# A change to a kernel

A Trainium2 kernel in Tile. Each change is traced through the code before it is run; then its result is given, and at the end why.

## The inputs

From the reference program:

~~~python
kernel_name = 'mk_hybrid_d2_jaxref_r8_0173d2'
~~~

The reference program's inputs, by name, type and shape:

~~~text
L0_attn_a_u: float32 [8, 512, 128]
L0_attn_a_a_params: float32 [64]
L0_attn_a_B_w: float32 [128, 128]
L0_attn_a_C_w: float32 [128, 128]
L0_attn_a_D: float32 [128]
L0_attn_b_Wq: float32 [4, 128, 128]
L0_attn_b_bq: float32 [4, 128]
L0_attn_b_Wk: float32 [4, 128, 128]
L0_attn_b_bk: float32 [4, 128]
L0_attn_b_Wv: float32 [4, 128, 128]
L0_attn_b_bv: float32 [4, 128]
L0_attn_b_Wo: float32 [4, 128, 128]
L0_attn_b_bo: float32 [4, 128]
L0_attn_b_W1: float32 [4, 128, 512]
L0_attn_b_b1: float32 [4, 512]
L0_attn_b_W2: float32 [4, 512, 128]
L0_attn_b_b2: float32 [4, 128]
L0_attn_b_ln1_s: float32 [4, 128]
L0_attn_b_ln1_b: float32 [4, 128]
L0_attn_b_ln2_s: float32 [4, 128]
L0_attn_b_ln2_b: float32 [4, 128]
L0_attn_b_lnf_s: float32 [128]
L0_attn_b_lnf_b: float32 [128]
L0_ffn_W1: float32 [512, 128]
L0_ffn_b1: float32 [512]
L0_ffn_W2: float32 [128, 512]
L0_ffn_b2: float32 [128]
L0_ffn_scale: float32 []
L1_attn_a_ln1_g: float32 [128]
L1_attn_a_ln1_b: float32 [128]
L1_attn_a_Wqkv: float32 [128, 384]
L1_attn_a_bqkv: float32 [384]
L1_attn_a_Wo: float32 [128, 128]
L1_attn_a_bo: float32 [128]
L1_attn_a_ln2_g: float32 [128]
L1_attn_a_ln2_b: float32 [128]
L1_attn_a_W1: float32 [128, 512]
L1_attn_a_b1: float32 [512]
L1_attn_a_W2: float32 [512, 128]
L1_attn_a_b2: float32 [128]
L1_attn_b_up_w: float32 [256, 128]
L1_attn_b_gate_w: float32 [256, 128]
L1_attn_b_conv_w: float32 [256, 4]
L1_attn_b_conv_b: float32 [256]
L1_attn_b_q_w: float32 [64, 256]
L1_attn_b_k_w: float32 [64, 256]
L1_attn_b_g_w: float32 [64, 256]
L1_attn_b_g_b: float32 [64]
L1_attn_b_tau_w: float32 [64, 256]
L1_attn_b_tau_b: float32 [64]
L1_attn_b_ig_w1: float32 [16, 256]
L1_attn_b_ig_w2: float32 [256, 16]
L1_attn_b_ig_b2: float32 [256]
L1_attn_b_residual_weight: float32 [256]
L1_attn_b_norm_weight: float32 [256]
L1_attn_b_down_w: float32 [128, 256]
L1_ffn_norm_scale: float32 [128]
L1_ffn_w_router: float32 [8, 128]
L1_ffn_w_up: float32 [8, 704, 128]
L1_ffn_w_down: float32 [8, 128, 352]
~~~

## The kernel

This version passes the check below. Parts that the changes do not touch are left out, as marked.

~~~python
import itertools
import math
from contextlib import ExitStack, contextmanager
import numpy as np
import concourse.bass as bass
import concourse.tile as tile
from concourse import mybir
from concourse._compat import with_exitstack
F32 = mybir.dt.float32
I32 = mybir.dt.int32
AF = mybir.ActivationFunctionType
ALU = mybir.AluOpType
AX = mybir.AxisListType
PSUM = bass.MemoryType.PSUM
SYNC = mybir.DependencyInfo(mybir.DependencyClass.Sync, mybir.DependencyReason.DATA)
P = 128
B = 8
S = 512
D = 128
NT = S // P
HALVES = 2
ATTENTION_BOUND = 60.0
TILES = (2 * B * S // HALVES + 8 * (P - 1)) // P
def braid(steps, width=2, lag=4):
    steps, live = iter(steps), []
# ... lines 26 to 32 left out
        for one in list(live):
# ... lines 34 to 38 left out
def in_program_order(tc):
    block = tc.nc.cur_bb
    first = len(block.bb.instructions)
# ... lines 42 to 45 left out
    for i in block.bb.instructions[first:]:
        if i.engine in engines:
            if i.engine in last:
                tc.add_manual_dep(i, last[i.engine], ORDER, reason="the order in which it is written")
# ... lines 50 to 52 left out
        out, group = [], None
# ... lines 54 to 64 left out
    left, right = (parse(side) for side in pattern.split("->"))
    assert left[0] == right[0] == ["p"]
    left, right = left[1:], right[1:]
    dims = {}
    for group, n in zip(left, a.shape, strict=True):
# ... lines 70 to 77 left out
    def __init__(self, shape, real=None, banks=None, name=""):
        self.shape, self.real, self.banks, self.name = shape, real, banks, name
        self.uses = []
        self.ops, self.by_op = [], {}
        self.bank = None
class Ref:
    def __init__(self, place, steps=(), rows=None, idx=None):
        self.place, self.steps = place, steps
        self.rows = rows or (0, place.shape[0])
        self.idx = np.arange(math.prod(place.shape[1:])).reshape(place.shape[1:]) if idx is None else idx
# ... lines 88 to 90 left out
    def _then(self, step, rows=None, idx=None):
        return Ref(self.place, self.steps + (step,), rows or self.rows, self.idx if idx is None else idx)
    def __getitem__(self, key):
        key = key if isinstance(key, tuple) else (key,)
        a, b, step = key[0].indices(self.rows[1] - self.rows[0])
        assert step == 1
        rows = (self.rows[0] + a, self.rows[0] + b)
        idx = self.idx[key[1:]] if len(key) > 1 else self.idx
        return self._then(lambda ap: ap[key], rows, idx)
    def rearrange(self, pattern, **sizes):
        return self._then(lambda ap: ap.rearrange(pattern, **sizes), None, numpy_rearrange(self.idx, pattern, sizes))
    def to_broadcast(self, shape):
        return self._then(lambda ap: ap.to_broadcast(shape), None, np.broadcast_to(self.idx, shape[1:]))
    def real(self):
        ap = self.place.real
        for step in self.steps:
            ap = step(ap)
        return ap
    def span(self):
        return self.rows[0], self.rows[1], int(self.idx.min()), int(self.idx.max()) + 1
def shaped(ref, shape):
    if len(shape) == 2:
        return ref.rearrange("p (a b) -> p a b", b=shape[1])
    if len(shape) == 3:
# ... lines 115 to 121 stand in the diff
    def __getattr__(self, method):
        return lambda *args, **kw: self.flow.either((self.engine, method, args, kw))
BIG = 1e9
# ... lines 125 to 131 stand in the diff
        AF.Exp: "e", AF.Tanh: "eg", AF.Gelu: "g", AF.Silu: "s", AF.Sigmoid: "m", AF.Ln: "l",
    }
    def __init__(self, tc):
        self.tc, self.nc = tc, tc.nc
        self.ops, self.by_op = [], {}
        self.thread, self.age, self.worked = None, 0.0, {None: 0.0}
        for engine in ("tensor", "vector", "scalar", "gpsimd", "sync"):
            setattr(self, engine, Face(self, engine))
    def turn(self, thread, age):
        self.thread, self.age = thread, age
        self.worked.setdefault(thread, 0.0)
    def have(self, tile):
        return Ref(Place(list(tile.shape), tile))
    def ps(self, shape, banks="a"):
        n = math.prod(shape[1:])
        ref = Ref(Place([P, 512], banks=banks))
        return shaped(ref[0 : shape[0], 0:n], shape[1:])
    def either(self, *ways):
        _, _, args, kw = ways[0]
        outs = [args[0] if args else kw["out"]] + ([kw["accum_out"]] if "accum_out" in kw else [])
        ins = [v for _, _, a, k in ways for v in (*a[1:], *k.values()) if isinstance(v, Ref) and not any(v is o for o in outs)]
        def emit(engine, method, args, kw):
            real = lambda v: v.real() if isinstance(v, Ref) else v
            host = getattr(self.nc, engine)
            return lambda: getattr(host, method)(*[real(v) for v in args], **{n: real(v) for n, v in kw.items()})
# ... lines 157 to 159 left out
    def several(self, engine, cost, calls):
        outs = [args[0] for _, args, _ in calls]
        ins = [v for _, args, kw in calls for v in (*args[1:], *kw.values()) if isinstance(v, Ref)]
        host = getattr(self.nc, engine)
        def emit():
            real = lambda v: v.real() if isinstance(v, Ref) else v
            for method, args, kw in calls:
                getattr(host, method)(*[real(v) for v in args], **{n: real(v) for n, v in kw.items()})
        return self.op([(engine, cost, emit, None)], ins, outs)
    def op(self, ways, ins=(), outs=(), after=(), lag=None):
        o = Op()
        o.n, o.ways, o.rank = len(self.ops), ways, self.age + self.worked[self.thread]
        o.thread = self.thread
        if ways[0][0] == "tensor":
            self.worked[self.thread] += ways[0][1]
        o.succs, o.ready, o.end, o.groups, o.lag = [], {}, None, [], lag
        preds = set(a.n for a in after)
        for refs, write in ((ins, False), (outs, True)):
            for r in refs:
# ... lines 179 to 181 left out
                p0, p1, lo, hi = span = r.span()
                keep = []
# ... lines 184 to 198 left out
        o.preds = preds
        self.ops.append(o)
        return o
    def dma(self, out, in_, pick=lambda ap: ap, cost=0.65, lag=2.2, **more):
        def emit():
# ... lines 204 to 216 stand in the diff
        return fields
    def table(self, engine, args, kw):
        if engine != "scalar":
            return None
        return next((self.SETS[v] for v in (*args, *kw.values()) if isinstance(v, AF) and v in self.SETS), None)
    def cost(self, engine, method, args, kw):
# ... lines 223 to 225 left out
        if engine == "tensor":
# ... lines 227 to 229 left out
            lhs = args[1] if len(args) > 1 else kw["lhsT"]
            rows = lhs.shape[0]
            cost = max(0.2235, n * 0.001675)
# ... lines 233 to 258 stand in the diff
        ops = self.ops
        for o in ops:
            o.left = len(o.preds)
            for p in o.preds:
# ... lines 263 to 268 left out
        free = {e: 0.0 for e in ("tensor", "vector", "scalar", "gpsimd", "sync")}
# ... lines 270 to 296 left out
        while len(order) < len(ops):
            best, claims = None, []
            for e, some in cands.items():
                pick = None
                for o, way in some:
# ... lines 302 to 308 stand in the diff
                        start += self.LEAN
                    key = (start, o.rank, o.n)
                    if pick is None or key < pick[0]:
# ... lines 312 to 344 left out
            waiting = [x.rank for some in cands.values() for x, _ in some]
# ... lines 346 to 351 left out
        first = min(o.n for o in place.ops)
# ... lines 353 to 367 left out
    def emit(self, tiles):
        with in_program_order(self.tc):
            for o, _ in self.order:
                for place in self._groups(o):
                    place.real = tiles[place.bank]
                o.emit()
class Net:
    def __init__(self, ctx, tc, drams, offsets):
        self.tc, self.nc = tc, tc.nc
        self.drams, self.offsets = drams, offsets
        self.const = ctx.enter_context(tc.tile_pool(name="const", bufs=1))
        self.bufs = {}
        self.turn = 0
        self.turn_of = 0
        self.x = self.const.tile([P, B * NT, D], F32, name="x")
        self.packs = {}
    @contextmanager
    def banks(self, **bufs):
        before = self.bufs
        with self.tc.tile_pool(name="psum", bufs=2, space=PSUM, reuse_waits="tile") as self.psum:
# ... lines 388 to 390 left out
    def ps(self, shape, tag="a"):
        tag = tag if tag in self.bufs else "a"
        return self.psum.tile(shape, F32, tag=tag, name=f"ps_{tag}", bufs=self.bufs[tag])
    def load(self, name, pool=None, queue=None, parts=1, rows=None):
        dram = self.drams[name]
# ... lines 396 to 399 left out
        step = -(-n // parts)
        for at in range(0, n, step):
            (queue or self.nc.sync).dma_start(t[:, at : at + step], dram[:, at : at + step])
        fields = {}
        for key, (at, shape) in self.offsets[name].items():
# ... lines 405 to 423 left out
    def norm(self, src, dst, n=NT, split=False):
        self.norm_end(src, dst, self.norm_start(src, n), split)
    def norm_start(self, src, n=NT):
        nc = self.nc
        st = self.small.tile([P, n, 6], F32, name="ln_st")
        mv = self.small.tile([P, n, 2], F32, name="ln_mv")
        rs = self.small.tile([P, n], F32, name="ln_rs")
# ... lines 431 to 435 left out
    def norm_end(self, src, dst, found, split=False):
        nc = self.nc
        mv, rs = found
# ... lines 439 to 451 left out
    def flip(self, src, dst, scale=None, bias=None, tag="b"):
        nc = self.nc
        pt = self.ps([P, NT, P], tag)
        for t in range(NT):
            nc.tensor.transpose(pt[:, t, :], src[:, t, :], self.ident)
        flat = pt.rearrange("p t d -> p (t d)")
# ... lines 458 to 483 left out
    py = k.ps([P, NT, D], "c")
# ... lines 485 to 490 left out
def project(k, at, w, bias=None, tag="c"):
    nc = k.nc
    py = k.ps([P, NT, D], tag)
# ... lines 494 to 499 left out
    def __init__(self, base):
        self.base, self.words, self.at = base, base.shape[1], 0
    def take(self, *shape, at=None):
        n = math.prod(shape)
        at = self.at if at is None else at
        assert at + n <= self.words, (at, n, self.words)
        self.at = max(self.at, at + n)
        return shaped(self.base[:, at : at + n], shape)
class LnBits:
    def __init__(self, lane):
        self.st, self.mv = lane.take(NT, 6), lane.take(NT, 2)
        self.rs, self.nm = lane.take(NT), lane.take(NT)
def f_stats(k, f, src, bits):
    for t in range(NT):
        f.vector.bn_stats(bits.st[:, t, :], src[:, t, :])
        f.vector.bn_aggr(bits.mv[:, t, :], bits.st[:, t, :])
    f.gpsimd.tensor_scalar(bits.rs, bits.mv[:, :, 1], 1e-5, None, ALU.add)
    f.gpsimd.tensor_tensor(bits.rs, bits.rs, k.mhalf[:, :NT], ALU.pow)
    f.vector.scalar_tensor_tensor(bits.nm, bits.mv[:, :, 0], -1.0, bits.rs, ALU.mult, ALU.mult)
def f_normal(k, f, src, dst, bits, first=0, by=None):
    rs, nm = by or (bits.rs, bits.nm)
# ... lines 521 to 529 left out
    pt = f.ps([P, NT, P])
# ... lines 531 to 534 left out
    WORDS = 3968
    def __init__(self, base):
        self.lane = lane = Lane(base)
        self.xe, self.hn, self.ht = lane.take(NT, D), lane.take(NT, D), lane.take(S)
        at = lane.at
        self.km, self.kp = lane.take(NT, D), lane.take(NT, D)
        self.qm, self.qp = lane.take(S), lane.take(S)
        self.g = lane.take(4, S, at=at)
        self.gs, self.kv = lane.take(D), lane.take(D + 16)
        self.att, self.at = lane.take(S, at=at), lane.take(NT, D, at=at + 512)
        self.den = lane.take(NT, 16)
        self.bits = LnBits(lane)
# ... lines 547 to 582 left out
    xe, hn, ht, bits = n.xe, n.hn, n.ht, n.bits
    f_stats(k, f, x, bits)
    f_normal(k, f, x, n.at, bits)
    f.vector.scalar_tensor_tensor(xe, n.at, math.sqrt(D), w["pos"], ALU.mult, ALU.add)
# ... lines 587 to 637 left out
        py = f.ps([P, NT, D])
# ... lines 639 to 650 left out
    WORDS = 4160
    def __init__(self, base):
        lane = Lane(base)
        self.z, self.zt = lane.take(NT, D), lane.take(S)
        at = lane.at
        self.w1, self.w2 = lane.take(4, D), lane.take(4, D)
        self.g = lane.take(4, S)
        self.t1, self.t2, self.v, self.vc, self.vs, self.zd = (
            lane.take(S, at=at + 512 * j) for j in range(6)
        )
        self.bits = LnBits(lane)
# ... lines 662 to 675 left out
    cost = late.take(S)
# ... lines 677 to 704 left out
    cost, sint, into, back = tables
# ... lines 706 to 708 left out
    f.gpsimd.tensor_tensor(n.zd.rearrange("p (t d) -> p t d", d=D), n.z, k.row["D"][:, None, :].to_broadcast([P, NT, D]), ALU.mult)
# ... lines 710 to 719 left out
    py = f.ps([P, NT, D])
    for t in range(NT):
        at = slice(t * P, (t + 1) * P)
# ... lines 723 to 753 left out
    py = f.ps([P, NT, D])
# ... lines 755 to 759 left out
    WORDS = 1024 + 4096 + 1024 + 2048 + 2 * 60 + 2 * B + 64
    def __init__(self, base):
        lane = Lane(base)
        self.rot = [lane.take(S), lane.take(S)]
        at = lane.at
        self.pr = [lane.take(4, S) for i in range(2)]
        self.qm, self.strips = lane.take(2, S), lane.take(NT, 16, 32)
        self.hn, self.ht = lane.take(NT, D, at=at), lane.take(S, at=at + 512)
        self.ra, self.rb = lane.take(S, at=at + 1024), lane.take(S, at=at + 1536)
        self.od = [lane.take(S, at=at + 2048 + 512 * i) for i in range(2)]
        self.rows = lane.take(12, D, at=at)
        self.bits = [(LnBits(lane), lane.take(NT), lane.take(NT)) for i in range(2)]
        self.top = lane.take(2, B)
        self.den = [lane.take(4 * NT, 2, 1) for i in range(2)]
# ... lines 774 to 779 left out
    fold0, cs, rows = att.rows[:, 0, :], att.rows[:, 1:3, :], att.rows[:, 3:12, :]
# ... lines 781 to 787 left out
    for to, at, n in jobs:
# ... lines 789 to 792 left out
        row = rows[0:1, at : at + n, :].rearrange("p a b -> p (a b)")
        f.vector.scalar_tensor_tensor(to[0:1, :], row, c, to[0:1, :], ALU.mult, ALU.add)
def causal_steps(k, f, b, w, att, lane, saved):
    x = f.have_x(b)
    bits, rs, nm = att.bits[b % 2]
# ... lines 798 to 815 left out
        add = (att.rot[i], att.ra, att.rb, ALU.add)
# ... lines 817 to 826 left out
    turn = 0
    waiting = []
    def values(cells, pr):
        for i, u, at in cells:
# ... lines 831 to 849 left out
        pt = f.ps([P, NT, P])
        for t in range(NT):
            f.tensor.transpose(pt[:, t, :], od[:, t * P : (t + 1) * P], k.ident)
        by = pt.rearrange("p u (g r c) -> p (u g) r c", r=2, c=16)
# ... lines 854 to 859 left out
    for p in range(2):
# ... lines 861 to 873 left out
        ):
# ... lines 875 to 908 left out
            waiting.append((cells, pr))
# ... lines 910 to 920 left out
    add = (x, x, z, ALU.add)
# ... lines 922 to 931 left out
    py = f.ps([P, NT, D])
# ... lines 933 to 938 left out
def causal_end(k, f, w, att):
# ... lines 940 to 943 left out
    worst = att.rot[0][:, B : B + 1]
    f.vector.tensor_reduce(worst, pb, AX.X, ALU.max)
    f.vector.tensor_scalar(f.have(k.bad)[:, 0:1], worst, ATTENTION_BOUND, None, ALU.is_gt)
# ... lines 947 to 954 stand in the diff
        f.have_x = lambda b: whole[:, b * NT : (b + 1) * NT, :]
        def space(name, words):
            return f.have(one.tile([P, words], F32, name=name))
        def fetch(b):
            f.dma(f.have_x(b), k.drams["u"][b].rearrange("(t p) d -> p t d", p=P), cost=P * S * 4 / f.BYTES)
# ... lines 960 to 967 left out
        for b in range(4, B):
            fetch(b)
        wl = f.load(k, "lc", space("w_lc", 2948))
        late = Lane(space("front_kept", 1024 + 4 * D + 4 * (D + 16)))
        lanes = [EncLane(space(f"enc{i}", EncLane.WORDS)) for i in range(WIDTH)]
# ... lines 973 to 984 stand in the diff
        tmp = lanes[-1].lane
        turn = itertools.cycle(fronts)
        f.turn("tables", -500.0)
        tmp.at = 0
        tables = rotate_tables(k, f, wa, tmp, late)
        def before(b):
# ... lines 991 to 1002 left out
        tmp.at = 0
        wv = encoder_fold(k, f, we, tmp, late)
        for lane in lanes:
# ... lines 1006 to 1031 left out
    col, row = k.col, k.row
    H, DK = 16, 8
    with ExitStack() as stack:
        one = stack.enter_context(tc.tile_pool(name="cau1", bufs=1))
# ... lines 1036 to 1129 left out
        braid((after(b) for b in range(B)), lag=3)
def moe_block(k, out=None):
    nc, tc = k.nc, k.tc
    w = k.packs["m"]
    E, HID, ROW = 8, 352, 1088
    BIG = 1.0e30
    seqs = B // HALVES
    n = seqs * NT
    with ExitStack() as stack:
        pool = stack.enter_context(tc.tile_pool(name="moe", bufs=2))
        p3 = stack.enter_context(tc.tile_pool(name="moe3", bufs=3))
        def route(half):
            xs = k.slots_in[half]
            xn = pool.tile([P, n, D], F32, name="xn")
# ... lines 1144 to 1183 left out
            nc.tensor.matmul(pre, w["before"], flat, start=True, stop=True)
# ... lines 1185 to 1225 left out
            for t in range(n):
                for i in range(2):
# ... lines 1228 to 1233 left out
                    if rows:
                        tc.declare_no_dep(made.ins, group=group, reason="no two of them write the same row")
                        tc.add_manual_dep(made.ins, rows[0].name, SYNC, reason="what it overwrites")
# ... lines 1237 to 1260 left out
        def experts(half, off, scattered):
            xs, ys = k.slots_in[half], k.slots_out[half]
            for first in range(0, TILES, 4):
                m = min(4, TILES - first)
                rows = slice(first * P, (first + m) * P)
                xr = p3.tile([P, 4, D], F32, name="xr")
                got = nc.sync.dma_start(xr[:, 0:m, :], xs[rows].rearrange("(t p) d -> p t d", p=P))
                for one in scattered:
                    tc.add_manual_dep(got.ins, one.name, SYNC, reason="any of them may write here")
# ... lines 1270 to 1272 left out
                xt = p3.tile([P, 4, P], F32, name="xt")
                nc.scalar.activation(xt[:, 0:m, :], pt[:, 0:m, :], AF.Copy, scale=k.col["m_ns"])
                yr = p3.tile([P, 4, D], F32, name="yr")
# ... lines 1276 to 1285 left out
                    nc.tensor.matmul(pg, xt[:, j, :], w["experts"][:, bass.ds(o + HID, HID)], start=True, stop=True)
# ... lines 1287 to 1346 left out
def gated_general(k):
# ... lines 1348 to 1351 left out
    DI, K, C = 256, 64, 64
    NC = S // C
    with tc.tile_pool(name="gen1", bufs=1) as one, tc.tile_pool(name="gen", bufs=2) as pool:
# ... lines 1355 to 1362 left out
        for pair in range(B // 2):
# ... lines 1364 to 1530 left out
            for hb in range(2):
# ... lines 1532 to 1561 left out
                for t in range(NT):
                    xt = k.x[:, b * NT + t, :]
                    nc.vector.scalar_tensor_tensor(xt, py[:, t, :], rs[:, t : t + 1], xt, ALU.mult, ALU.add)
class MoeLane:
    N = HALVES * NT
    WORDS = 0
# ... lines 1568 to 1590 stand in the diff
        self.yr = [lane.take(4, D) for i in range(2)]
        self.turn = {}
    WORDS = 1024 + 2048 + 1152 + 768 + 1024
    def next(self, name):
        i = self.turn[name] = self.turn.get(name, -1) + 1
        some = getattr(self, name)
        return some[i % len(some)]
# ... lines 1598 to 1602 left out
def moe_ready(k, f, box):
    for g in box.g:
        f.gpsimd.memset(g, 0.0)
def moe_enter(k, f, w, b, h, box):
# ... lines 1607 to 1623 stand in the diff
            ("scalar", "activation", (*args, AF.Identity), dict(scale=up[:, t : t + 1], bias=bits.nm[:, t : t + 1])),
            ("vector", "tensor_scalar", (*args, up[:, t : t + 1], bits.nm[:, t : t + 1], ALU.mult, ALU.add), {}),
        )
    pt, zt = f.ps([P, NT, P]), box.next("zt")
# ... lines 1628 to 1634 left out
def moe_route(k, f, w, half, h, box):
    E, ROW = 8, 1088
# ... lines 1637 to 1645 stand in the diff
    rev = w["rev"][:, None, :].to_broadcast([P, n, E])
    v.tensor_reduce(m[:, 0, :], s, AX.X, ALU.max)
    v.tensor_tensor(key, s, wide(0), ALU.is_equal)
# ... lines 1649 to 1658 left out
    flat = hot.rearrange("p t e -> p (t e)")
    both = f.ps([P, 2, n, E])
# ... lines 1661 to 1675 left out
    steps = w["iota"][:, None, 0:n].to_broadcast([P, E, n])
# ... lines 1677 to 1691 left out
    for i, hot_i in enumerate((hot1, hot2)):
# ... lines 1693 to 1727 stand in the diff
        q[0:1, 1, None, :].to_broadcast([1, TILES, E]),
        ALU.is_ge,
    )
    v.tensor_reduce(h.ex[0:1], h.own[0:1], AX.X, ALU.add)
# ... lines 1732 to 1737 left out
    v.tensor_tensor(e, e, wide(2), ALU.mult)
# ... lines 1739 to 1758 stand in the diff
                off[0:1, i : i + 1].real(),
                engines=[mybir.EngineType.PE],
                min_val=0,
                max_val=(E - 1) * ROW,
                skip_runtime_bounds_check_because="clamped where it is made",
            )
            all_of = experts.real()
            nc.tensor.matmul(pg.real(), xt.real(), all_of[:, bass.ds(o + HID, HID)], start=True, stop=True)
            nc.tensor.matmul(pv.real(), xt.real(), all_of[:, bass.ds(o, HID)], start=True, stop=True)
        return emit
    def deep(i, held, py, gt, experts):
        def emit():
            o, all_of = held[i], experts.real()
            for q in range(3):
                nc.tensor.matmul(
                    py.real(),
                    gt[:, q, :].real(),
                    all_of[:, bass.ds(o + 2 * HID + q * D, D)],
                    start=(q == 0),
                    stop=(q == 2),
                )
        return emit
    held = {}
# ... lines 1782 to 1792 stand in the diff
        scaled(f, xt[:, 0:m, :], pt[:, 0:m, :], k.col["m_ns"])
        for j in range(m):
            i = first + j
            g, gt = box.next("g"), box.next("gt")
# ... lines 1797 to 1801 left out
            pt = f.ps([P, 3, P])
            for q in range(3):
                f.tensor.transpose(pt[:, q, :], g[:, q * P : (q + 1) * P], k.ident)
# ... lines 1805 to 1835 stand in the diff
            f.op([("sync", 0.65, leave, None)], [x], [])
class GatedLane:
    WORDS = 1024 + 2048 + 2048 + 9 * S + 384 + 256 + S + 64 + 2 * 52 + 64
    def __init__(self, base):
# ... lines 1840 to 1852 left out
        here = lane.at
# ... lines 1854 to 1859 left out
def gated_fold(k, f, w, lane):
    DI = 256
# ... lines 1862 to 1896 left out
def gated_steps(k, f, pair, n, w):
    DI, K = 256, 64
# ... lines 1899 to 2056 left out
    for hb in range(2):
# ... lines 2058 to 2072 left out
        for t in range(NT):
            xt = x[:, t, :]
            v.scalar_tensor_tensor(xt, py[:, t, :], rs[:, t : t + 1], xt, ALU.mult, ALU.add)
def second_block(k, out):
    nc, tc = k.nc, k.tc
    with tc.tile_pool(name="second", bufs=1) as one:
        f = Flow(tc)
        whole = f.have(k.x)
        f.have_x = lambda b: whole[:, b * NT : (b + 1) * NT, :]
        def space(name, words, dtype=F32):
# ... lines 2083 to 2100 stand in the diff
            f.turn(("combine", half, out is None), age)
            moe_combine(k, f, half, hs[half], box, out)
        def gated(half, age):
# ... lines 2104 to 2122 stand in the diff
    k = Net(ctx, tc, drams, offsets)
    k.ident = k.load("ident", queue=nc.scalar)["ident"]
    k.col = k.load("col", queue=nc.scalar)
    k.mhalf = k.const.tile([P, 8], F32, name="mhalf")
# ... lines 2127 to 2130 left out
    nc.gpsimd.dma_start(k.lnf.rearrange("p a d -> p (a d)"), drams["lnf"].to_broadcast([P, 2 * D]))
    k.all1 = k.const.tile([P, P], F32, name="all1")
    nc.gpsimd.memset(k.all1, 1.0)
    k.slots_in = [tc.dram_tile([TILES * P, D], F32, name=f"slots_in{i}") for i in range(HALVES)]
# ... lines 2135 to 2140 stand in the diff
    own.append(("first", "e", pool, pool.enter_context(tc.tile_pool(name="w_e", bufs=1))))
    k.row = k.load("row", queue=nc.gpsimd, rows=P)
    k.erow = k.load("erow", own[0][3], nc.gpsimd, rows=P)
    def place(name):
        return k.banks(**(dict(a=2, s=2, o=2) if name == "causal" else dict(a=4, b=2, c=2)))
    flat = k.x.rearrange("p t d -> p (t d)")
# ... lines 2147 to 2149 left out
    k.small = ctx.enter_context(tc.tile_pool(name="small", bufs=4))
    k.work = ctx.enter_context(tc.tile_pool(name="work", bufs=2))
    with place("moe"):
# ... lines 2153 to 2157 left out
        said = k.const.tile([1, 1], I32, name="said")
        nc.vector.tensor_reduce(flag, pw, AX.X, ALU.max)
        nc.vector.tensor_copy(said, flag)
    large = nc.values_load(said, min_val=0, max_val=1, skip_runtime_bounds_check_because="a comparison's result")
# ... lines 2162 to 2167 stand in the diff
                k.load("l", pool)
                k.load("s", pool)
# ... lines 2170 to 2173 left out
            with tc.tile_pool(name="w_again", bufs=1) as pool:
# ... lines 2175 to 2180 left out
class Pack:
    def __init__(self, rows, dtype=np.float32):
        self.rows, self.dtype = rows, dtype
        self.parts, self.offsets, self.at = [], {}, 0
    def add(self, name, a):
        a = np.asarray(a)
        assert a.dtype == self.dtype and a.shape[0] <= self.rows, (name, a.dtype, a.shape)
        flat = a.reshape(a.shape[0], -1)
        if a.shape[0] < self.rows:
            flat = np.concatenate([flat, np.zeros((self.rows - a.shape[0], flat.shape[1]), self.dtype)])
        self.parts.append(flat)
        self.offsets[name] = (self.at, tuple(a.shape[1:]))
        self.at += flat.shape[1]
    def array(self):
        return np.ascontiguousarray(np.concatenate(self.parts, axis=1))
def _constants():
# ... lines 2197 to 2207 left out
    half = D // 2
    freq = np.exp(np.arange(half, dtype=f) * f(-math.log(10000.0) / (half - 1))).astype(f)
    pos = ((np.arange(S, dtype=f) + f(1.0))[:, None] * freq[None, :]).astype(f).astype(np.float64)
    pos = np.concatenate([np.sin(pos), np.cos(pos)], axis=-1).astype(f)
# ... lines 2212 to 2219 left out
    c["cosq"], c["sinq"] = (cos / math.sqrt(8)).astype(f), (sin * sign / math.sqrt(8)).astype(f)
    c["every4"] = ((i[:, None] // 8) % 4 == np.arange(4)[None, :]).astype(f)
    later = np.zeros((P, S), f)
    later[:, S - P :] = np.where(i[None, :] > i[:, None], f(1e30), f(0.0))
# ... lines 2224 to 2230 stand in the diff
    c["within"] = np.broadcast_to((np.arange(S) % P != 0).astype(f), (P, S))
    j, t = (i % 64)[:, None], np.arange(64)[None, :]
# ... lines 2233 to 2238 left out
def _layout(inp):
# ... lines 2240 to 2291 left out
    again.add("l_bv", np.broadcast_to(bqkv[None, 2 * D :], (P, D)))
    m = Pack(P)
    m.add("wr", lf("w_router").T)
# ... lines 2295 to 2300 stand in the diff
    m.add("experts", experts.transpose(1, 0, 2).reshape(P, 8 * 1088))
    g = Pack(P)
    g.add("up", lb("up_w").T)
# ... lines 2304 to 2360 left out
~~~

## The check

Each version is built for the chip and then run in the instruction-level simulator with its race detector on. The run must end, and the outputs must be finite and agree with the reference within bounds. A version can fail by a data race, a semaphore race, a deadlock, NaN or inf, wrong values, a read of memory that it has not written, or a refusal by the build. The simulator fills memory that was never written with NaN and refuses most reads of bytes that still belong to an earlier tile. Tile gives a tile its slot at its first write; tiles of one tag take their slots in the order in which the code first writes them, while other ready work may be reordered; a deadlock over slots is found when the kernel is built. The race detector takes semaphore waits and drains, with what follows from them, as order. Queue order serves between TensorE's matmuls and transposes, except in the row-tile case below; on another engine it does not order a compute instruction's write after an earlier compute instruction's read, whatever the distance. It also counts as data races, when nothing orders them, two engines on one PSUM bank and 32-partition quadrant, reads included; two matmuls from different row tiles of one tiling mode into one bank and quadrant; and two Pool instructions in which different Q7 cores both read or both write the same 16 partitions, the cores being counted from each operand's start partition. A wait on an engine's compute instruction covers its earlier compute instructions. Most reads of SBUF or PSUM bytes last written under another tensor's name are refused, padding included.

## Change 1, to the kernel above

~~~diff
--- before.py
+++ after.py
@@ -115,7 +115,7 @@
         return ref.rearrange("p (a b c) -> p a b c", b=shape[1], c=shape[2])
     return ref
 class Op:
-    __slots__ = ("n", "engine", "cost", "emit", "preds", "succs", "left", "rank", "groups", "ready", "end", "lag", "ways", "thread")
+    __slots__ = ("n", "engine", "cost", "emit", "preds", "succs", "left", "rank", "groups", "ready", "end", "lag", "ways", "thread", "what")
 class Face:
     def __init__(self, flow, engine):
         self.flow, self.engine = flow, engine
@@ -125,7 +125,8 @@
 ALL = list(range(8))
 BANKS = dict(a=ALL, s=ALL)
 class Flow:
-    LAG = dict(tensor=0.12, vector=0.09, scalar=0.09, gpsimd=0.12, sync=0.05)
+    LAG = dict(tensor=0.12, vector=0.17, scalar=0.17, gpsimd=0.12, sync=0.05)
+    SELF = dict(tensor=0.0, vector=0.1, scalar=0.1, gpsimd=0.12, sync=0.05)
     LEAN = 0.3
     BYTES = 190e3
     SETS = {
@@ -204,13 +205,12 @@
             real = lambda v: v.real() if isinstance(v, Ref) else v
             self.nc.sync.dma_start(real(out), pick(real(in_)))
         return self.op([("sync", cost, emit, None)], [in_], [out], lag=lag, **more)
-    def load(self, k, name, whole, parts=1):
+    def load(self, k, name, whole, parts=1, head=0):
         dram = k.drams[name]
         n = dram.shape[1]
-        step = -(-n // parts)
-        for at in range(0, n, step):
-            some = slice(at, min(n, at + step))
-            self.dma(whole[:, some], dram[:, some], cost=dram.shape[0] * (some.stop - at) * 4 / self.BYTES)
+        step = -(-(n - head) // parts)
+        for some in [slice(0, head)] * bool(head) + [slice(at, min(n, at + step)) for at in range(head, n, step)]:
+            self.dma(whole[:, some], dram[:, some], cost=dram.shape[0] * (some.stop - some.start) * 4 / self.BYTES)
         fields = {}
         for key, (at, shape) in k.offsets[name].items():
             fields[key] = shaped(whole[:, at : at + math.prod(shape)], shape)
@@ -233,26 +233,28 @@
             return cost / 4 if rows <= 32 or out.shape[0] <= 32 else cost / 2 if rows <= 64 or out.shape[0] <= 64 else cost
         if engine == "scalar":
             at = [v for v in (kw.get("scale"), kw.get("bias")) if hasattr(v, "shape")]
-            return 0.16 + n * 0.00083 + 0.1 * len(at) + (0.19 if "accum_out" in kw else 0.0)
+            return 0.08 + n * 0.00083 + 0.1 * len(at) + (0.19 if "accum_out" in kw else 0.0)
         if engine == "vector":
             if method == "bn_stats":
-                return 0.14 + n * 0.001
+                return 0.07 + n * 0.001
             if method == "bn_aggr":
-                return 0.176
+                return 0.1
             if method == "reciprocal":
-                return 0.13 + n * 0.0071
+                return 0.05 + n * 0.0071
             if method == "tensor_tensor_scan":
-                return 0.15 + n * 0.00208
+                return 0.07 + n * 0.00208
             near = any(isinstance(v, Ref) and v.place.banks for v in (*args[1:], *kw.values()))
             far = any(hasattr(v, "shape") and len(v.shape) == 2 and v.shape[1] == 1 for v in args[2:])
             if method in ("tensor_scalar", "tensor_copy", "memset") and not near and n > 8:
-                return 0.21 + n * (0.001 if far else 0.0006)
-            return 0.15 + n * 0.00105
+                return (0.13 + n * 0.001) if far else (0.06 + n * 0.0006)
+            return 0.07 + n * 0.00105 + (0.05 if far else 0.0)
         if engine == "gpsimd":
             if any(v is ALU.pow for v in args):
-                return 1.04
+                return 0.26 + 0.196 * n
             if n <= 8:
                 return 0.23
+            if method == "affine_select":
+                return 0.15 + n * 0.00096
             return 0.15 + n * 0.0023
         return 0.05
     def run(self, banks, reserve=1):
@@ -302,7 +304,7 @@
                     at, where = room(o)
                     if at is None:
                         continue
-                    start = max([free[e], at] + [t for of, t in o.ready.items() if of != e or of in ("sync", "gpsimd")])
+                    start = max([free[e], at] + [t + (self.SELF[e] - self.LAG[e] if of == e and e in ("vector", "scalar") else 0.0) for of, t in o.ready.items() if of != e or e != "tensor"])
                     if e == "scalar" and way[3] and (loaded is None or loaded not in way[3]):
                         start += 1.28
                     if len(o.ways) > 1 and e != o.ways[0][0]:
@@ -947,8 +949,7 @@
 def first_block(k, saved):
     nc, tc = k.nc, k.tc
     WIDTH, FRONT = 4, 2
-    AGE = [40.0 * b + (60.0 - 35.0 * (b - 3) if b > 3 else 0.0) for b in range(B)]
-    LATE = [a - 100.0 for a in AGE]
+    AGE, LATE = FIRST[:B], [a - FIRST[B] for a in FIRST[:B]]
     with tc.tile_pool(name="first", bufs=1) as one:
         f = Flow(tc)
         whole = f.have(k.x)
@@ -973,12 +974,7 @@
         fronts = [FrontLane(space(f"front{i}", FrontLane.WORDS)) for i in range(FRONT)]
         shared = Lane(space("pair", 10 * D))
         pair = (shared.take(2, D), shared.take(8, D))
-        zero = shared.base.real()
-        nc.gpsimd.memset(zero, 0.0)
-        for t in k.slots_in:
-            nc.gpsimd.dma_start(
-                t.rearrange("(t p) d -> p t d", p=P), zero[:, None, 0:D].to_broadcast([P, TILES, D])
-            )
+        nc.gpsimd.memset(shared.base.real(), 0.0)
         att = CausalLane(swing)
         k.less = one.tile([P, 1], F32, name="less")
         nc.gpsimd.memset(k.less, -1.0)
@@ -1568,23 +1564,24 @@
     def __init__(self, base, ints):
         n, e = B // HALVES * NT, 8
         lane = Lane(base)
-        self.r, self.m = lane.take(8, n, e), lane.take(8, n)
-        self.by, self.full, self.q = lane.take(3, e, n), lane.take(e, n), lane.take(4, e)
+        self.r, self.by = lane.take(8, n, e), lane.take(3, e, n)
+        self.high = lane.take(2 * n, TILES, at=0)
+        self.m, self.full, self.q = lane.take(8, n), lane.take(e, n), lane.take(4, e)
         self.c = lane.take(2, n)
         self.own = self.by.rearrange("p a e t -> p (a e t)")[:, 0 : TILES * e].rearrange("p (i e) -> p i e", e=e)
-        self.ex = lane.take(TILES)
-        self.bits = [(LnBits(lane), lane.take(NT), lane.take(NT), lane.take(NT)) for i in range(B // HALVES)]
-        self.pos = ints[:, 0 : 2 * n].rearrange("p (i t) -> p i t", t=n)
-        self.off = ints[0:1, 2 * n : 2 * n + TILES]
-        self.scatters, self.loads, self.stores, self.gathers = [], [], [], []
+        self.ex, self.src = lane.take(TILES), lane.take(TILES)
+        self.bits = [(LnBits(lane), lane.take(2, NT), lane.take(NT)) for i in range(B // HALVES)]
+        self.get, self.put = ints[:, 0:TILES], ints[:, TILES : 2 * TILES]
+        self.off = ints[0:1, 2 * TILES : 3 * TILES]
+        self.saves, self.gathers, self.puts, self.loads, self.written = [], [], [], [], []
     @staticmethod
     def words():
         n, e = B // HALVES * NT, 8
-        return 8 * n * e + 8 * n + 4 * e * n + 4 * e + 2 * n + TILES + B // HALVES * NT * 13
+        return 8 * n * e + 8 * n + 4 * e * n + 4 * e + 2 * n + 2 * TILES + B // HALVES * NT * 13
 class ExpertLane:
-    def __init__(self, base, xn, y):
+    def __init__(self, base, xn, y, low):
         lane = Lane(base)
-        self.xn, self.y = xn, y
+        self.xn, self.y, self.low = xn, y, low
         self.zt = [lane.take(S) for i in range(2)]
         self.xr, self.xt = [lane.take(4, D) for i in range(2)], [lane.take(4, P) for i in range(2)]
         self.g, self.gt = [lane.take(3 * P) for i in range(3)], [lane.take(3, P) for i in range(2)]
@@ -1607,17 +1604,24 @@
     E = 8
     q = b % (B // HALVES)
     x = f.have_x(b)
-    bits, rs, nm, up = h.bits[q]
-    f_stats(k, f, x, bits)
-    f.gpsimd.tensor_tensor(rs, bits.rs, bits.rs, ALU.mult)
-    f.gpsimd.tensor_tensor(rs, rs, bits.mv[:, :, 1], ALU.mult)
-    f.gpsimd.tensor_scalar(rs, rs, 1e-6, None, ALU.add)
-    f.gpsimd.tensor_tensor(rs, rs, k.mhalf[:, :NT], ALU.pow)
-    f.gpsimd.tensor_tensor(rs, rs, bits.rs, ALU.mult)
-    f.gpsimd.tensor_scalar(up, bits.rs, 1.0, None, ALU.add)
-    f.vector.scalar_tensor_tensor(nm, bits.mv[:, :, 0], -1.0, rs, ALU.mult, ALU.mult)
-    xn = box.xn[:, q * NT : (q + 1) * NT, :]
+    bits, both, up = h.bits[q]
+    nm = bits.rs
+    v, var = f.vector, bits.mv[:, :, 1]
+    for t in range(NT):
+        v.bn_stats(bits.st[:, t, :], x[:, t, :])
+        v.bn_aggr(bits.mv[:, t, :], bits.st[:, t, :])
+    v.tensor_scalar(both[:, 1, :], var, 1.0 + 1e-6, 1e-11, ALU.mult, ALU.add)
+    v.tensor_scalar(both[:, 0, :], var, 1e-5, None, ALU.add)
+    flat = both.rearrange("p a t -> p (a t)")
+    f.gpsimd.tensor_tensor(flat, flat, k.mhalf[:, : 2 * NT], ALU.pow)
+    one, rs = both[:, 0, :], both[:, 1, :]
+    v.scalar_tensor_tensor(nm, bits.mv[:, :, 0], -1.0, rs, ALU.mult, ALU.mult)
+    v.tensor_scalar(up, one, 1.0, None, ALU.add)
+    v.scalar_tensor_tensor(bits.nm, bits.mv[:, :, 0], -1.0, one, ALU.mult, ALU.mult)
+    xn = box.next("xn")
     f_normal(k, f, x, xn, bits, 0, (rs, nm))
+    rows = k.rows_in[b // (B // HALVES)][q * S : (q + 1) * S].rearrange("(t p) d -> p t d", p=P)
+    h.saves.append(f.op([("scalar", 0.45, lambda: k.nc.scalar.dma_start(rows, xn.real()), None)], [xn], [], after=h.gathers, lag=2.6))
     for t in range(NT):
         args = (x[:, t, :], x[:, t, :])
         f.either(
@@ -1637,9 +1641,8 @@
     BIG_SCORE = 1.0e30
     n = B // HALVES * NT
     tc, nc = k.tc, k.nc
-    xs, xn = k.slots_in[half], box.xn
     s, e, key, hot1, s2, hot2, hot, at = (h.r[:, i] for i in range(8))
-    m, q, c, pos, off = h.m, h.q, h.c, h.pos, h.off
+    m, q, c, off = h.m, h.q, h.c, h.off
     v = f.vector
     def wide(i):
         return m[:, i, :, None].to_broadcast([P, n, E])
@@ -1693,35 +1696,6 @@
         v.tensor_tensor(key, hot_i, at, ALU.mult)
         v.tensor_reduce(m[:, 6 + i, :], key, AX.X, ALU.add)
     v.tensor_scalar(m[:, 6:8, :], m[:, 6:8, :], float(TILES * P - 1), None, ALU.min)
-    v.tensor_copy(pos, m[:, 6:8, :])
-    k.turn_of += 1
-    group = f"rows{k.turn_of}"
-    rows = []
-    def scatter(t, i):
-        def emit():
-            made = nc.gpsimd.indirect_dma_start(
-                out=xs,
-                out_offset=bass.IndirectOffsetOnAxis(ap=pos[:, i, t : t + 1].real(), axis=0),
-                in_=xn[:, t, :].real(),
-                in_offset=None,
-            )
-            if rows:
-                tc.declare_no_dep(made.ins, group=group, reason="no two of them write the same row")
-                tc.add_manual_dep(made.ins, rows[0].name, SYNC, reason="what it overwrites")
-            tc.add_to_no_dep_group(group, made.ins)
-            rows.append(made.ins)
-        return emit
-    before, h.scatters = h.loads, []
-    for t in range(n):
-        for i in range(2):
-            one = f.op(
-                [("gpsimd", 1.26, scatter(t, i), None)],
-                [pos[:, i, t : t + 1], xn[:, t, :]],
-                after=before + h.scatters[:1],
-                lag=2.2,
-            )
-            h.scatters.append(one)
-    h.rows = rows
     v.tensor_tensor(
         h.own[0:1],
         w["iota"][0:1, 0:TILES, None].to_broadcast([1, TILES, E]),
@@ -1739,20 +1713,76 @@
     for i, hot_i in enumerate((hot1, hot2)):
         v.tensor_tensor(key, hot_i, e, ALU.mult)
         v.tensor_reduce(c[:, i, :], key, AX.X, ALU.add)
+    hi, lo = m[:, 0:2, :].rearrange("p i t -> p (i t)"), m[:, 2:4, :].rearrange("p i t -> p (i t)")
+    pos, dest = m[:, 6:8, :].rearrange("p i t -> p (i t)"), w["dest"].rearrange("p i t -> p (i t)")
+    v.tensor_scalar(hi, pos, 1.0 / P, -127.0 / 256.0, ALU.mult, ALU.add)
+    v.tensor_scalar(hi, hi, WHOLE, None, ALU.add)
+    v.tensor_scalar(hi, hi, -WHOLE, None, ALU.add)
+    v.scalar_tensor_tensor(lo, hi, -float(P), pos, ALU.mult, ALU.add)
+    v.tensor_tensor(
+        h.high,
+        hi[:, :, None].to_broadcast([P, 2 * n, TILES]),
+        w["iota"][:, None, 0:TILES].to_broadcast([P, 2 * n, TILES]),
+        ALU.is_equal,
+    )
+    v.tensor_tensor(h.high, h.high, dest[:, :, None].to_broadcast([P, 2 * n, TILES]), ALU.mult)
+    pt = f.ps([P, TILES])
+    for at in range(0, 2 * n, 4):
+        low = box.next("low")
+        v.tensor_tensor(
+            low,
+            lo[:, at : at + 4, None].to_broadcast([P, 4, P]),
+            w["iota"][:, None, :].to_broadcast([P, 4, P]),
+            ALU.is_equal,
+        )
+        f.several(
+            "tensor",
+            0.9,
+            [
+                ("matmul", (pt, low[:, j, :], h.high[:, at + j, :]), dict(start=(at + j == 0), stop=(at + j == 2 * n - 1)))
+                for j in range(4)
+            ],
+        )
+    spare, steps = h.ex, w["iota"][:, 0:TILES]
+    v.tensor_scalar(h.src, pt, 0.0, None, ALU.is_equal)
+    v.tensor_scalar(spare, steps, float(2 * P), dest[:, 0:1], ALU.mult, ALU.add)
+    v.scalar_tensor_tensor(spare, spare, float(2 * n * P), h.src, ALU.add, ALU.mult)
+    v.tensor_tensor(spare, spare, pt, ALU.add)
+    v.tensor_copy(h.put, spare)
+    v.tensor_scalar(h.src, pt, 0.5, -0.75, ALU.mult, ALU.add)
+    v.tensor_scalar(h.src, h.src, WHOLE, None, ALU.add)
+    v.tensor_scalar(h.src, h.src, -WHOLE, 0.0, ALU.add, ALU.max)
+    v.tensor_copy(h.get, h.src)
+WHOLE = float(2**23)
 def moe_experts(k, f, w, half, h, box):
     HID, ROW, E = 352, 1088, 8
     nc, tc = k.nc, k.tc
-    xs, ys, off = k.slots_in[half], k.slots_out[half], h.off
-    before, h.loads, h.stores = h.gathers, [], []
-    scattered, written = h.scatters, h.rows
-    def fetch(xr, m, rows):
+    xs, ys, off = k.rows_in[half], k.rows_out[half], h.off
+    before, saved, h.gathers, h.puts, h.saves = h.loads, h.saves, [], [], []
+    k.turn_of += 1
+    group, written = f"rows{k.turn_of}", []
+    h.written = written
+    def get(x, i):
+        return lambda: nc.gpsimd.indirect_dma_start(
+            out=x.real(),
+            out_offset=None,
+            in_=xs,
+            in_offset=bass.IndirectOffsetOnAxis(ap=h.get[:, i : i + 1].real(), axis=0),
+        )
+    def put(y, i):
         def emit():
-            got = nc.sync.dma_start(xr[:, 0:m, :].real(), xs[rows].rearrange("(t p) d -> p t d", p=P))
-            for one in written:
-                tc.add_manual_dep(got.ins, one.name, SYNC, reason="any of them may write here")
+            made = nc.gpsimd.indirect_dma_start(
+                out=ys,
+                out_offset=bass.IndirectOffsetOnAxis(ap=h.put[:, i : i + 1].real(), axis=0),
+                in_=y.real(),
+                in_offset=None,
+            )
+            if written:
+                tc.declare_no_dep(made.ins, group=group, reason="no two of them write the same row")
+                tc.add_manual_dep(made.ins, written[0].name, SYNC, reason="what it overwrites")
+            tc.add_to_no_dep_group(group, made.ins)
+            written.append(made.ins)
         return emit
-    def keep(yr, m, rows):
-        return lambda: nc.sync.dma_start(ys[rows].rearrange("(t p) d -> p t d", p=P), yr[:, 0:m, :].real())
     def wide(i, held, pg, pv, xt, experts):
         def emit():
             o = held[i] = nc.values_load(
@@ -1782,11 +1812,12 @@
     experts = w["experts"]
     for first in range(0, TILES, 4):
         m = min(4, TILES - first)
-        rows = slice(first * P, (first + m) * P)
         xr, xt, yr = box.next("xr"), box.next("xt"), box.next("yr")
-        h.loads.append(
-            f.op([("sync", 0.65, fetch(xr, m, rows), None)], [], [xr[:, 0:m, :]], after=scattered, lag=3.4)
-        )
+        for j in range(m):
+            i = first + j
+            h.gathers.append(
+                f.op([("gpsimd", 1.26, get(xr[:, j, :], i), None)], [h.get[:, i : i + 1]], [xr[:, j, :]], after=saved, lag=2.2)
+            )
         pt, py = f.ps([P, 4, P]), f.ps([P, 4, D])
         for j in range(m):
             f.tensor.transpose(pt[:, j, :], xr[:, j, :], k.ident)
@@ -1805,31 +1836,37 @@
             f_copy(f, gt, pt)
             f.op([("tensor", 0.68, deep(i, held, py[:, j, :], gt, experts), None)], [gt, experts], [py[:, j, :]])
         scaled(f, yr[:, 0:m, :], py[:, 0:m, :], 0.5)
-        h.stores.append(
-            f.op([("sync", 0.65, keep(yr, m, rows), None)], [yr[:, 0:m, :]], [], after=before, lag=3.0)
-        )
+        for j in range(m):
+            i = first + j
+            h.puts.append(
+                f.op(
+                    [("gpsimd", 1.26, put(yr[:, j, :], i), None)],
+                    [yr[:, j, :], h.put[:, i : i + 1]],
+                    [],
+                    after=before + h.puts[:1],
+                    lag=2.2,
+                )
+            )
 def moe_combine(k, f, half, h, box, out=None):
-    nc = k.nc
-    ys, pos, c = k.slots_out[half], h.pos, h.c
-    h.gathers = []
-    def gather(y, i, at):
-        return lambda: nc.gpsimd.indirect_dma_start(
-            out=y.real(),
-            out_offset=None,
-            in_=ys,
-            in_offset=bass.IndirectOffsetOnAxis(ap=pos[:, i, at : at + 1].real(), axis=0),
-        )
+    nc, tc = k.nc, k.tc
+    c, written, h.loads = h.c, h.written, []
+    ys = k.rows_out[half][1 : 1 + 2 * B // HALVES * S, :].rearrange("(t p i) d -> p t i d", p=P, i=2)
+    def load(y, at):
+        def emit():
+            got = nc.sync.dma_start(y.real(), ys[:, at : at + 2])
+            for one in written:
+                tc.add_manual_dep(got.ins, one.name, SYNC, reason="any of them may write here")
+        return emit
     for q in range(B // HALVES):
         b = half * (B // HALVES) + q
         x = f.have_x(b)
-        for t in range(NT):
-            for i in range(2):
-                at = q * NT + t
-                y = box.next("y")
-                h.gathers.append(
-                    f.op([("gpsimd", 1.26, gather(y, i, at), None)], [pos[:, i, at : at + 1]], [y], after=h.stores, lag=2.2)
-                )
-                f.vector.scalar_tensor_tensor(x[:, t, :], y, c[:, i, at : at + 1], x[:, t, :], ALU.mult, ALU.add)
+        for t in range(0, NT, 2):
+            at, y = q * NT + t, box.next("y")
+            h.loads.append(f.op([("sync", 0.65, load(y, at), None)], [], [y], after=h.puts, lag=2.6))
+            for j in range(2):
+                for i in range(2):
+                    xt, ct = x[:, t + j, :], c[:, i, at + j : at + j + 1]
+                    f.vector.scalar_tensor_tensor(xt, y[:, j, i, :], ct, xt, ALU.mult, ALU.add)
         if out is not None:
             def leave(b=b, x=x):
                 nc.sync.dma_start(out[b].rearrange("(t p) d -> p t d", p=P), x.real())
@@ -2083,18 +2120,20 @@
             return f.have(one.tile([P, words], dtype, name=name))
         seqs = B // HALVES
         f.turn("load", -1000.0)
-        w = f.load(k, "m", space("w_m", k.drams["m"].shape[1]), parts=8)
+        w = f.load(k, "m", space("w_m", k.drams["m"].shape[1]), parts=8, head=k.offsets["m"]["experts"][0])
         wg = f.load(k, "g", space("w_g", k.drams["g"].shape[1]))
-        hs = [MoeLane(space(f"moe{i}", MoeLane.words()), space(f"pos{i}", 96, I32)) for i in range(HALVES)]
-        rows = shaped(space("rows", seqs * NT * D), (seqs * NT, D))
-        box = ExpertLane(space("experts", ExpertLane.WORDS), rows, [space(f"y{i}", D) for i in range(8)])
+        hs = [MoeLane(space(f"moe{i}", MoeLane.words()), space(f"pos{i}", 3 * TILES + 3, I32)) for i in range(HALVES)]
+        rows = [shaped(space(f"rows{i}", NT * D), (NT, D)) for i in range(2)]
+        low = [shaped(space(f"low{i}", 4 * P), (4, P)) for i in range(2)]
+        y = [shaped(space(f"y{i}", 4 * D), (2, 2, D)) for i in range(2)]
+        box = ExpertLane(space("experts", ExpertLane.WORDS), rows, y, low)
         pairs = [GatedLane(space(f"gated{i}", GatedLane.WORDS)) for i in range(2)]
         moe_ready(k, f, box)
-        def moe(half, age, out=None):
+        def moe(half, first, age, out=None):
             for b in range(half * seqs, half * seqs + seqs):
-                f.turn(("enter", half, out is None), age)
+                f.turn(("enter", half, out is None), first)
                 moe_enter(k, f, w, b, hs[half], box)
-            f.turn(("route", half, out is None), age)
+            f.turn(("route", half, out is None), first)
             moe_route(k, f, w, half, hs[half], box)
             f.turn(("experts", half, out is None), age)
             moe_experts(k, f, w, half, hs[half], box)
@@ -2104,19 +2143,20 @@
             for i in range(2):
                 f.turn(("gated", half, i), age)
                 gated_steps(k, f, 2 * half + i, pairs[i], wg)
-        moe(0, AGES[0])
+        moe(0, AGES[0], AGES[1])
         f.turn("fold", 0.0)
         gated_fold(k, f, wg, Lane(space("gated_kept", GATED_FOLD)))
-        gated(0, AGES[1])
-        moe(1, AGES[2])
-        moe(0, AGES[3], out)
-        gated(1, AGES[4])
-        moe(1, AGES[5], out)
+        gated(0, AGES[2])
+        moe(1, AGES[3], AGES[4])
+        moe(0, AGES[5], AGES[6], out)
+        gated(1, AGES[7])
+        moe(1, AGES[8], AGES[9], out)
         with k.banks(w=8):
             tiles = [k.ps([P, S], "w") for i in range(8)]
             f.run(BANKS)
             f.emit(tiles)
-AGES = [30.0, 10.0, 80.0, 110.0, 60.0, 50.0]
+AGES = [-190.0, 25.0, -38.0, 95.0, 80.0, 15.0, 147.0, 26.0, 20.0, -20.0]
+FIRST = [-42.0, 69.0, 68.0, 152.0, 185.0, 190.0, 195.0, 205.0, 94.0]
 @with_exitstack
 def net_kernel(ctx: ExitStack, tc: tile.TileContext, drams, offsets, out):
     nc = tc.nc
@@ -2135,6 +2175,8 @@
     k.slots_out = [tc.dram_tile([TILES * P, D], F32, name=f"slots_out{i}") for i in range(HALVES)]
     k.bad = k.const.tile([P, 16], F32, name="bad")
     nc.gpsimd.memset(k.bad, 0.0)
+    k.rows_in = [tc.dram_tile([B // HALVES * S, D], F32, name=f"rows_in{i}") for i in range(HALVES)]
+    k.rows_out = [tc.dram_tile([1 + 2 * B // HALVES * S + 2 * TILES * P, D], F32, name=f"rows_out{i}") for i in range(HALVES)]
     saved = tc.dram_tile([P, B * NT * D], F32, name="saved")
     own = []
     pool = ctx.enter_context(ExitStack())
@@ -2162,6 +2204,12 @@
     with tc.If(large > 0):
         nc.sync.dma_start(flat, saved)
         with tc.tile_pool(name="w_m", bufs=1) as late:
+            zero = late.tile([P, D], F32, name="zero")
+            nc.gpsimd.memset(zero, 0.0)
+            for t in k.slots_in:
+                nc.gpsimd.dma_start(
+                    t.rearrange("(t p) d -> p t d", p=P), zero[:, None, :].to_broadcast([P, TILES, D])
+                )
             k.load("m", late, parts=2)
             k.load("g", late)
             with tc.tile_pool(name="w_again", bufs=1) as pool:
@@ -2224,7 +2272,9 @@
     c["later"] = later
     c["rev"] = np.broadcast_to(np.arange(8, 0, -1).astype(f), (P, 8))
     c["before"] = (i[:, None] < i[None, :]).astype(f)
-    c["iota"] = np.broadcast_to(np.arange(64).astype(f), (P, 64))
+    c["iota"] = np.broadcast_to(np.arange(P).astype(f), (P, P))
+    at = np.arange(B // HALVES * NT)[None, None, :] * P + i[:, None, None]
+    c["dest"] = (1 + 2 * at + np.arange(2)[None, :, None]).astype(f)
     c["two64"] = (i[:, None] // 64 == i[None, :] // 64).astype(f)
     c["two"] = (i[:, None] // 64 == np.arange(2)[None, :]).astype(f)
     c["within64"] = np.broadcast_to((np.arange(S) % 64 != 0).astype(f), (P, S))
@@ -2295,6 +2345,7 @@
     m.add("rev", c["rev"])
     m.add("before", c["before"])
     m.add("iota", c["iota"])
+    m.add("dest", c["dest"])
     down = np.concatenate([lf("w_down").transpose(0, 2, 1), zeros(8, 32, D)], axis=1)
     down = down.reshape(8, 3, P, D).transpose(0, 2, 1, 3).reshape(8, P, 3 * D)
     experts = np.concatenate([lf("w_up").transpose(0, 2, 1), down], axis=2)
~~~

### Trace

1. Hunks in order.
- Op gains a slot "what". Flow gets new LAG and SELF, and the cost and start estimates change. These touch only the offline order.
- Flow.load gets `head`.
- first_block takes its ages from FIRST and loses the zeroing of slots_in, which moves into the `tc.If(large > 0)` branch.
- MoeLane is re-laid: `high` overlays `r` and `by` at word 0, `src` is added, and `get`/`put` replace `pos`.
- ExpertLane takes `low`, and xn and y become rotating lists.
- moe_enter saves xn to rows_in. moe_route inverts the permutation by matmul.
- moe_experts gathers from rows_in and scatters to rows_out. moe_combine loads rows_out plainly.
- second_block changes its spaces and AGES. New DRAM tiles rows_in and rows_out appear, iota grows to 128 columns, and `dest` is added.

2. Sizes. TILES = (4096 + 1016)//128 = 39 and n = 16. `r` is 1024 words and `by` is 384, so lane.at = 1408. `high` is 32*39 = 1248 words at 0, which fits. `own` lies at 1024..1336 and overlaps `high`, but `h.high` is written after `v.tensor_reduce(h.ex[0:1], h.own[0:1], ...)`, and both views share one Place, so the spans in `op` see the overlap. The ints space holds 3*39+3 = 120 words and off ends at 117. mhalf has 8 columns and `2 * NT` is 8.

3. Flow.load with head: the slices are 0..head, then eight from head to n. Each column is covered once, and the cost uses `some.stop - some.start`. For "g", head is 0 and `[...] * bool(0)` is empty. This closes.

4. SBUF growth: rows go from 2048 words to 2*512, y stays 1024 in all (8*128 against 2*512), and low adds 1024. Those three cancel. What is left is small: 39 words per lane for src, less the removed bits, and 96 words for iota and dest. No space sum is called for.

5. moe_enter: `both[:, 1, :]` = var*(1+1e-6)+1e-11. Formerly rs = (var/(var+1e-5) + 1e-6)^-1/2 * (var+1e-5)^-1/2, and the product under the root is var + 1e-6*(var+1e-5), which is the same. nm aliases bits.rs, and nothing else in this version writes bits.rs in this function. The xn save reads the rotating tile through op's ins, so a later overwrite is recorded as dependent on it. It has `after=h.gathers`, and the DRAM tile rows_in is ordered by Tile. No fault here.

6. The moe_route inversion. Slot `pos` is in `m[:, 6:8, :]`, clamped to `float(TILES * P - 1)` = 4991. The before version used the same pos as row indices into a tensor of TILES*P rows, and the `before` matrix is strict (`i[:, None] < i[None, :]`), so ranks and slots count from 0. The lines that finish pos are partly left out; the clamp and the row count fit only a zero base, since 39 tiles is the exact worst case.

7. Does hi equal floor(pos/128)? For pos = 128a+b the first line gives a + b/128 - 0.49609375.
- Middle: pos = 2000, a = 15, b = 80, value 15.1289; +8388608 rounds to 8388623; minus gives 15. Right.
- Last: 4991, a = 38, b = 127, value 38.496; gives 38. Right.
- First: pos = 0, value -0.49609375. The sum with WHOLE = 2^23 is 8388607.50390625, which is below 2^23. There fp32 has spacing 0.5, so the stored result is 8388607.5. The next line gives hi = -0.5, not 0.

8. How far does that reach? b = 31 with a = 0: 0.2421875 - 0.49609375 = -0.2539, the sum rounds to 8388607.5, hi = -0.5. b = 32: -0.246 rounds to 8388608, hi = 0. So slots 0..31 get -0.5. Slots with a >= 1 have a positive argument and round to integers. No max follows here, unlike h.src, where `-WHOLE, 0.0, ALU.add, ALU.max` clips exactly such negatives. The Trainium skill's page on VectorE says compute is FP32, and each of the three is a separate instruction storing fp32, so no wider intermediate rescues it.

9. Consequence. `hi is_equal iota` with -0.5 against 0..38 is never true, so the high row is all zero for these entries, and lo = pos + 64 does not matter. In pt, rows 0..31 of column 0 stay 0. Then h.src = 1 for them and `put` is 4096 + 1 + 2p, the spare area. The get index clips to 0, a legal row.

10. Who then writes the result row `dest` of these up to 32 token choices? Only `put` scatters write rows_out, and each dest appears only through pt. So for half 0 up to 32 of the rows 1..4096 are never written. Expert 0 receives about 512 of 4096 choices, so slots 0..31 are filled on any ordinary input. Nothing printed initialises rows_out.

11. moe_combine loads `ys[:, at : at + 2]` over all rows 1..4096, so it takes those rows as they are. The first MoE call of half 0 already does this, before any earlier call could leave old values. Memory never written holds NaN.

12. Remaining places. src: pt = 1 gives -0.25, a tie that rounds to 0; pt = 2 gives 0.25 → 0; pt = 3 gives 0.75 → 1; right. Spare rows end at 4096 + 9728 + 255 = 14079 against 14081 rows, in bounds. The 32 matmuls into pt run start on the first and stop on the last, on one engine, and each `several` names pt as output, so they keep order. pt is [P, 39] within a bank, and VectorE reads only one PSUM input in each of the four later uses.

13. Ordering in DRAM: put scatters are a no-dep group writing distinct rows (spare rows are distinct by i and p), and each later one waits on written[0]. Each load adds a SYNC dependency on all of `written`. The gathers come `after=saved` and on the tracked rows_in tile. The moved zeroing writes slots_in inside the If branch, before its only remaining user, moe_block. No race stands out.

14. Weighing: the rounding at slots 0..31 is met on every schedule and comes out as NaN from the unwritten rows of rows_out. A report as a never-written read is the near alternative; wrong values would follow only if that DRAM held finite bytes. The rows_out tile as a whole does have writers, so the forecast is that the fault shows as NaN in y and x.

Verdict before the run: it produces NaN or inf (chance of passing: 7 in 100).

### Result

The version produced NaN or inf.

~~~text
NonfiniteError: rows_out0_81 has 4096 nan elements, 6.25%
~~~

## Trying a fix

Steps 7 to 11 found this fault. The message's 4096 NaN elements of `rows_out0_81` are 32 rows of 128, matching slots 0 to 31; 6.25% of 65536 makes them part of one [P, 2, 2, D] load. A repair must make `hi` zero for those slots.

~~~diff
--- before.py
+++ after.py
@@ -1718,5 +1718,5 @@
     v.tensor_scalar(hi, pos, 1.0 / P, -127.0 / 256.0, ALU.mult, ALU.add)
     v.tensor_scalar(hi, hi, WHOLE, None, ALU.add)
-    v.tensor_scalar(hi, hi, -WHOLE, None, ALU.add)
+    v.tensor_scalar(hi, hi, -WHOLE, 0.0, ALU.add, ALU.max)
     v.scalar_tensor_tensor(lo, hi, -float(P), pos, ALU.mult, ALU.add)
     v.tensor_tensor(
~~~

The maximum turns -0.5 into 0 for slots 0 to 31 and leaves every other `hi` alone, since those are whole and not negative. `lo` then equals `pos`, so every choice enters `pt` and every row 1 to 4096 is scattered. The same instruction form already stands at `h.src`. No space or operation is added. The remaining risk is a fault after the first `rows_out` load, such as a race in the second use of the DRAM rows. Chance of passing: 83 in 100.

The patched version passed the check.

The run confirms that zeroing `hi` for these slots clears the NaN and that no second fault follows in the simulator; the patched version was not run on a chip. The patch cures the fault, adds no ordering and gives up no part of the change. "No space or operation is added" is false of the operation: `ALU.max` is added, inside an instruction that was already there.

## Why change 1 failed

Rounding by adding and subtracting 2^23 is sure to give whole numbers only while the sum stays at or above 2^23; just below it fp32 still holds halves. The rule is fp32 rounding applied to the code's constants, and the Trainium skill's VectorE page gives FP32 compute. Before the change `pos` was copied straight to integer row indices, so no floor of `pos` over 128 was taken.

A chip would go wrong too (not run): the code never writes those rows, so `moe_combine` would add whatever the DRAM held.

The trace in hindsight. The forecast of NaN was right. Steps 7 and 8 decided it, and steps 9 to 11 carried it to the unwritten rows.

Step 1 is false in "xn and y become rotating lists" as to `y`: before the change it was already a list of eight tiles taken by `box.next("y")`, and only the number and size of its tiles change. Its "touch only the offline order" is too narrow: `run` compares the estimated starts of an operation's ways on different engines, so the estimates also bear on which engine an `either` runs on. Both are harmless here.

Step 4 is false in "less the removed bits": `h.bits` still takes 3·NT words beside LnBits, and `words()` keeps the 13, so none are removed. Its list also leaves out the two `pos` spaces, which grow from 96 to 120 words each, and the 128-word `zero` tile of the `tc.If` branch; this is harmless, as the patched version was built with them. Step 12 is false in "the four later uses": `pt` is read by three VectorE instructions.

Step 10's "about 512 of 4096 choices" was a guess; the message fits all 32 slots being filled, with their rows in one load. The computation that finishes `pos` before its clamp is partly left out, so step 6 inferred the zero base; the count of 32 rows and the pass of the patched version support it. Step 14's doubt between reports is settled: the NaN was reported in the DRAM tile, not in `y` or `x`.

To carry over. When a change rounds by adding and subtracting a large constant, try the smallest argument: if it is negative, its sum with 2^23 falls where fp32 has steps of 0.5, so follow any half or negative that results into whatever takes it for a whole index, such as an equality test.
